# Rework of the kernel's tail: rounding, transposed-activation copies, output adds and stores for the last row tiles shared out anew among ScalarE, VectorE, GpSimd and the sync queue

A Trainium2 kernel in raw Bass for eight cores, reviewed for correctness before it was run.

## The reference

~~~python
import numpy as np
import jax
import jax.numpy as jnp
def _softmax(x, axis=-1):
    return jax.nn.softmax(x, axis=axis)
def _gelu(x):
    return jax.nn.gelu(x, approximate=True)
def _silu(x):
    return jax.nn.silu(x)
def _sigmoid(x):
    return jax.nn.sigmoid(x)
def _layernorm(x, axis=-1, eps=1e-5):
    m = jnp.mean(x, axis=axis, keepdims=True)
    v = jnp.var(x, axis=axis, keepdims=True)
    return (x - m) / jnp.sqrt(v + eps)
def _scatter_add(tgt, idx, src, axis=0):
    return tgt.at[idx].add(src)
def _segment_sum(src, seg, n):
    return jax.ops.segment_sum(src, seg, n)
kernel_name = 'mk_seq_preln_d1_jaxref_1024_ff8b7b'
def setup_inputs(seed: int = 0):
    np.random.seed(seed)
    _w = jnp.asarray
    def _L0_attn_setup():
        import jax, jax.numpy as jnp
        import numpy as np
        D = 1024
        key = jax.random.key(seed)
        k0, k1, k2, k3 = jax.random.split(key, 4)
        x = jax.random.normal(k0, (4, 2048, D), dtype=jnp.float32)
        Wk = jax.random.normal(k1, (D, D), dtype=jnp.float32) * 0.02
        Wq = jax.random.normal(k2, (D, D), dtype=jnp.float32) * 0.02
        Wv = jax.random.normal(k3, (D, D), dtype=jnp.float32) * 0.02
        return {'x': x, 'Wk': Wk, 'Wq': Wq, 'Wv': Wv}
    _L0_attn_in = _L0_attn_setup()
    def _L0_ffn_setup():
        import jax, jax.numpy as jnp
        import numpy as np
        B, S, IN, OUT = (4, 8192, 1024, 1024)
        EPS = 1e-06
        def _xla_quantized_matmul(x2d, weight_q, weight_scale):
            amax = jnp.max(jnp.abs(x2d), axis=-1, keepdims=True)
            x_scale = jnp.maximum(amax, EPS) / 127.0
            x_q = jnp.clip(jnp.round(x2d / x_scale), -128, 127).astype(jnp.int8)
            acc = jax.lax.dot_general(x_q, weight_q, (((1,), (1,)), ((), ())), preferred_element_type=jnp.int32)
            return acc.astype(jnp.float32) * x_scale * weight_scale[None, :]
        key = jax.random.key(seed)
        k1, k2, k3, k4 = jax.random.split(key, 4)
        x = jax.random.normal(k1, (B, S, IN), dtype=jnp.float32)
        weight_q = jax.random.randint(k2, (OUT, IN), -128, 128, dtype=jnp.int32).astype(jnp.int8)
        weight_scale = jax.random.uniform(k3, (OUT,), dtype=jnp.float32, minval=0.001, maxval=0.01)
        bias = jax.random.normal(k4, (OUT,), dtype=jnp.float32) * 0.01
        return {'x': x, 'weight_q': weight_q, 'weight_scale': weight_scale, 'bias': bias}
    _L0_ffn_in = _L0_ffn_setup()
    _d = {
        "L0_attn_x": _L0_attn_in["x"],
        "L0_attn_Wk": _L0_attn_in["Wk"],
        "L0_attn_Wq": _L0_attn_in["Wq"],
        "L0_attn_Wv": _L0_attn_in["Wv"],
        "L0_ffn_weight_q": _L0_ffn_in["weight_q"],
        "L0_ffn_weight_scale": _L0_ffn_in["weight_scale"],
        "L0_ffn_bias": _L0_ffn_in["bias"],
    }
    _x0 = _d["L0_attn_x"]
    _d["L0_attn_x"] = jax.random.normal(jax.random.fold_in(jax.random.key(seed), 1), (8, 2048, 1024), dtype=_x0.dtype)
    del _x0
    return _d
def reference(L0_attn_x, L0_attn_Wk, L0_attn_Wq, L0_attn_Wv, L0_ffn_weight_q, L0_ffn_weight_scale, L0_ffn_bias):
    def _L0_attn_ref(x, Wk, Wq, Wv):
        import jax, jax.numpy as jnp
        import numpy as np
        D = 1024
        K = x @ Wk
        Q = x @ Wq
        V = x @ Wv
        N = Q.shape[-2]
        d = K.shape[-1]
        scores = jnp.einsum('bnd,bmd->bnm', Q, K) / jnp.sqrt(jnp.float32(d))
        causal = jnp.tril(jnp.ones((N, N), dtype=bool))
        scores = jnp.where(causal[None, :, :], scores, -jnp.inf)
        attn = jax.nn.softmax(scores, axis=-1)
        return attn @ V
    def _L0_ffn_ref(x, weight_q, weight_scale, bias):
        import jax, jax.numpy as jnp
        import numpy as np
        B, S, IN, OUT = (4, 8192, 1024, 1024)
        EPS = 1e-06
        def _xla_quantized_matmul(x2d, weight_q, weight_scale):
            amax = jnp.max(jnp.abs(x2d), axis=-1, keepdims=True)
            x_scale = jnp.maximum(amax, EPS) / 127.0
            x_q = jnp.clip(jnp.round(x2d / x_scale), -128, 127).astype(jnp.int8)
            acc = jax.lax.dot_general(x_q, weight_q, (((1,), (1,)), ((), ())), preferred_element_type=jnp.int32)
            return acc.astype(jnp.float32) * x_scale * weight_scale[None, :]
        orig_shape = x.shape
        x2d = x.reshape(-1, orig_shape[-1])
        out = _xla_quantized_matmul(x2d, weight_q, weight_scale)
        out = out.reshape(*orig_shape[:-1], out.shape[-1])
        out = out + bias
        return out
    x = L0_attn_x
    x = x + _L0_attn_ref(_layernorm(x, axis=-1), L0_attn_Wk, L0_attn_Wq, L0_attn_Wv)
    x = x + _L0_ffn_ref(_layernorm(x, axis=-1), L0_ffn_weight_q, L0_ffn_weight_scale, L0_ffn_bias)
    return x
~~~

## The kernel before

This version passed the check below.

~~~python
import numpy as np
import ml_dtypes
from contextlib import ExitStack
import concourse.bass as bass
import concourse.mybir as mybir
from concourse.bass_utils import run_bass_kernel_spmd
F32 = mybir.dt.float32
BF16 = mybir.dt.bfloat16
I8 = mybir.dt.int8
AF = mybir.ActivationFunctionType
ALU = mybir.AluOpType
AX = mybir.AxisListType
S, D = 2048, 1024
NT = S // 128
KC = D // 128
C_RND = 12582912.0
NEG_MASK = -1.0e30
LN_EPS = 1e-5
Q_EPS = 1e-6
NQB = 6
NV = 2 * NT
NM = 2 * KC
NQ = 2 * KC
NF = 2 * KC
FPT = 4
NX = 6
NT0 = 4
NTA = 6
ORDER = [t for z in range(NT // 2) for t in (NT - 1 - z, z)]
LAGA = 2
LAG = 4
LATE = NT - LAG - 1
NTP = NT - 2
SEMS = (
    "d_ident", "d_wqt", "d_mask", "d_wsb", "d_bb",
    "d_wv0", "d_wv1", "d_wv2", "d_wv3", "d_wv4", "d_wv5", "d_wv6", "d_wv7", "d_wq0", "d_wq1", "d_wq2", "d_wq3",
    "d_wk0", "d_wk1", "d_wk2", "d_wk3",
    "d_x0", "d_x1", "d_x2", "d_x3", "d_x4", "d_x5",
    "d_xr0", "d_xr1", "d_y0", "d_y1", "d_AT0", "d_AT1", "d_xqT0", "d_xqT1",
    "s_eps", "s_bn", "s_stat", "s_ln", "s_rstd", "s_xn",
    "s_trx", "s_xnT0", "s_xnT", "s_grp", "s_evV", "s_evW", "s_evF0", "s_evF",
    "s_sc", "s_max", "s_bias", "s_exp", "s_lsum", "s_linv",
    "s_av", "s_x1", "s_x1b",
    "s_bn2", "s_stat2", "s_negm2", "s_ln2", "s_rstd2", "s_nmr2", "s_xn1",
    "s_amax", "s_xsc", "s_inv", "s_xqf", "s_rnd", "s_trq", "s_xqT",
    "s_ffn", "s_t2", "s_out", "s_outl", "s_cst",
)
def build_nc():
    nc = bass.Bass("TRN2", target_bir_lowering=False,
                   dynamic_dma_scratch_size=8192)
    x_h = nc.dram_tensor("x", [S, D], F32, kind="ExternalInput").ap()
    wqT_h = nc.dram_tensor("wqT", [D, D], F32, kind="ExternalInput").ap()
    wkT_h = nc.dram_tensor("wkT", [D, D], F32, kind="ExternalInput").ap()
    wv_h = nc.dram_tensor("wv", [D, D], F32, kind="ExternalInput").ap()
    wqt_h = nc.dram_tensor("wqt", [D, D], I8, kind="ExternalInput").ap()
    wsb_h = nc.dram_tensor("wsb", [128, D], F32, kind="ExternalInput").ap()
    bb_h = nc.dram_tensor("bb", [128, D], F32, kind="ExternalInput").ap()
    mask_h = nc.dram_tensor("mask", [128, 128], BF16, kind="ExternalInput").ap()
    ident_h = nc.dram_tensor("ident", [128, 128], BF16, kind="ExternalInput").ap()
    y_h = nc.dram_tensor("y", [S, D], F32, kind="ExternalOutput").ap()
    off = [(nc.sbuf_base + 31) & ~31]
    def at(name, shape, dtype):
        nbytes = int(np.prod(shape[1:])) * mybir.dt.size(dtype)
        nbytes = (nbytes + 31) & ~31
        h = nc.alloc_sbuf_tensor_at(name, shape, dtype, offset=off[0])
        off[0] += nbytes
        return h
    ident = at("ident_sb", [128, 128], BF16)
    mask = at("mask_sb", [128, 128], BF16)
    st1 = [at(f"st1_{i}", [128, 32], F32) for i in range(4)]
    eps = at("eps", [128, 8], F32)
    st3 = [at(f"st3_{i}", [128, 32], F32) for i in range(6)]
    wsb = at("wsb_sb", [128, D], F32)
    bb = at("bb_sb", [128, D], F32)
    xr = [at(f"xr{i}", [128, D], F32) for i in range(2)]
    xnT = at("xnT", [128, KC * S], BF16)
    Vt = at("Vt", [128, NT * D], BF16)
    R = off[0]
    wqTs = at("wqT_sb", [128, KC * D], BF16)
    wkTs = at("wkT_sb", [128, KC * D], BF16)
    off[0] = R
    QT = at("QT", [128, KC * S], BF16)
    R = off[0]
    wvs = at("wv_sb", [128, KC * D], BF16)
    off[0] = R
    wqt = at("wqt_sb", [128, KC * D], BF16)
    Wm = at("Wm", [128, KC * D], BF16)
    R = off[0]
    xbuf = [at(f"xbuf{i}", [128, D], F32) for i in range(NX)]
    xnbuf = [at(f"xnbuf{i}", [128, D], BF16) for i in range(3)]
    p12_top = off[0]
    off[0] = R
    A_sb = [at(f"A_sb{i}", [128, S], BF16) for i in range(2)]
    AT_sb = [at(f"AT_sb{i}", [128, NT, 128], BF16) for i in range(2)]
    x1 = [at(f"x1_{i}", [128, D], F32) for i in range(2)]
    x1b = [at(f"x1b{i}", [128, D], F32) for i in range(4)]
    xn1 = at("xn1", [128, D], F32)
    xqf = at("xqf", [128, D], F32)
    xq = [at(f"xq{i}", [128, D], BF16) for i in range(2)]
    xqT = [at(f"xqT{i}", [128, KC, 128], BF16) for i in range(2)]
    t2 = at("t2", [128, D], F32)
    outf = [at(f"outf{i}", [128, D], F32) for i in range(2)]
    top = max(off[0], p12_top)
    assert top <= nc.sbuf_top, f"SBUF overflow: {top} > {nc.sbuf_top}"
    nc.sbuf_base = top
    psBF = nc.alloc_psum_tensor("psBF", [128, 2048], BF16)
    psF1 = nc.alloc_psum_tensor("psF1", [128, 1024], F32)
    psF2 = nc.alloc_psum_tensor("psF2", [128, 1024], F32)
    psF3 = nc.alloc_psum_tensor("psF3", [128, 1024], F32)
    def psT(par):
        return psBF[:, par * 1024:(par + 1) * 1024]
    def psQ(b):
        t_ = (psF1, psF2, psF3)[b // 2]
        return t_[:, (b % 2) * 512:(b % 2 + 1) * 512]
    psS = (psF1, psF2)
    psMM = psF3
    psFF = psBF[:].bitcast(F32)
    psTQ = [psMM[:].bitcast(BF16)[:, 0:1024], psMM[:].bitcast(BF16)[:, 1024:2048]]
    def psFFN(j, sl):
        t_ = {LATE + 1: psF2[:], LATE + 2: psF1[:], NT - 1: psMM[:]}.get(j, psFF)
        return t_[:, sl * 512:(sl + 1) * 512]
    def xn1_of(h):
        return xn1[:] if h < NT - 1 else A_sb[0][:].bitcast(F32)
    def xqf_of(h):
        return xqf[:] if h < NT - 1 else A_sb[1][:].bitcast(F32)
    def x1b_of(h):
        return x1b[h % 4] if h < NT - 1 else xr[(NT - 2) % 2]
    def t2_of(j):
        if j in (LATE + 1, NT - 1):
            return AT_sb[1][:].rearrange("p c r -> p (c r)").bitcast(F32)
        return xn1[:] if j == LATE + 2 else t2[:]
    def xqT_of(j):
        return AT_sb[0][:, 0:KC, :] if j == NTP - 1 else xqT[j % 2][:]
    groups = [("v", t, sl) for sl in range(2) for t in range(NT0)]
    groups += [("v", t, sl) for t in range(NT0, NT) for sl in range(2)]
    groups += [("m", ac, sl) for sl in range(2) for ac in range(KC)]
    groups += [("q", c, b4) for b4 in (3, 0, 2, 1) for c in range(KC)]
    def grp_dst(kind, c, b4):
        if kind == "v":
            return Vt[:, c * D + b4 * 512: c * D + (b4 + 1) * 512]
        if kind == "m":
            return Wm[:, c * D + b4 * 512: c * D + (b4 + 1) * 512]
        return QT[:, c * S + b4 * 512: c * S + (b4 + 1) * 512]
    def grp_ops(kind, c, b4, kc):
        if kind == "v":
            return (xnT[:, kc * S + c * 128: kc * S + (c + 1) * 128],
                    wvs[:, (b4 * KC + kc) * 512: (b4 * KC + kc + 1) * 512])
        if kind == "m":
            return (wqTs[:, kc * D + c * 128: kc * D + (c + 1) * 128],
                    wkTs[:, kc * D + b4 * 512: kc * D + (b4 + 1) * 512])
        return (Wm[:, kc * D + c * 128: kc * D + (c + 1) * 128],
                xnT[:, kc * S + b4 * 512: kc * S + (b4 + 1) * 512])
    def halves(i):
        nch = ORDER[i] + 1
        return [(lo, min(lo + 8, nch)) for lo in range(0, nch, 8)]
    def nhalf(i):
        return sum(len(halves(n)) for n in range(i + 1))
    def half_left(i, k):
        for n in range(i - 1, -1, -1):
            if len(halves(n)) > k:
                return nhalf(n - 1) + k + 1
        return 0
    def wide(i):
        return sum(len(halves(n)) == 2 for n in range(i + 1))
    with ExitStack() as ctx:
        e = ctx.enter_context
        sem = {s: e(nc.semaphore(s)) for s in SEMS}
        def wait(eng, name, n):
            if n > 0:
                eng.wait_ge(sem[name], n)
        def wait_x(eng, t):
            eng.wait_ge(sem[f"d_x{t % NX}"], 16 * (t // NX + 1))
        def sync_program(sy):
            sy.dma_start(ident[:], ident_h).then_inc(sem["d_ident"], 16)
            for t in range(NT):
                if t in (4, 5):
                    sy.wait_ge(sem[f"d_wv{(4, 6)[t - 4]}"], 16)
                if t >= NX:
                    sy.wait_ge(sem["s_xn"], t - NX + 1)
                sy.dma_start(xbuf[t % NX][:], x_h[t * 128:(t + 1) * 128, :]).then_inc(
                    sem[f"d_x{t % NX}"], 16)
            sy.wait_ge(sem["d_wk3"], 16)
            sy.dma_start(mask[:], mask_h).then_inc(sem["d_mask"], 16)
            sy.dma_start(wsb[:], wsb_h).then_inc(sem["d_wsb"], 16)
            sy.dma_start(bb[:], bb_h).then_inc(sem["d_bb"], 16)
            for it in range(NT + LAG + 1):
                i, r, m, j = it, it - 1, it - LAGA - 1, it - LAG - 1
                if 0 <= r < NT:
                    tr = ORDER[r]
                    if r >= 2:
                        sy.wait_ge(sem["s_x1"], 2 * (r - 1))
                    sy.dma_start(xr[r % 2][:], x_h[tr * 128:(tr + 1) * 128, :]).then_inc(
                        sem[f"d_xr{r % 2}"], 16)
                if 0 <= m < NTP:
                    sy.wait_ge(sem["s_rnd"], m + 1)
                    if m == NTP - 1:
                        sy.wait_ge(sem["s_av"], 2 * (NT - 1))
                    elif m >= 2:
                        sy.wait_ge(sem["s_ffn"], 2 * (m - 1))
                    sy.dma_start_transpose(xqT_of(m), xq[m % 2][:]).then_inc(
                        sem[f"d_xqT{m % 2}"], 16)
                if 0 <= j < NTP:
                    tj = ORDER[j]
                    sy.wait_ge(sem["s_out"], j + 1)
                    sy.dma_start(y_h[tj * 128:(tj + 1) * 128, :], outf[j % 2][:]).then_inc(
                        sem[f"d_y{j % 2}"], 16)
                if i < NT:
                    nch = ORDER[i] + 1
                    sy.wait_ge(sem["s_exp"], nhalf(i))
                    if i >= 2:
                        sy.wait_ge(sem["s_av"], 2 * (i - 1))
                    sy.dma_start_transpose(AT_sb[i % 2][:, 0:nch, :],
                                           A_sb[i % 2][:, 0:nch * 128]).then_inc(
                        sem[f"d_AT{i % 2}"], 16)
            for j in range(NTP, NT):
                tj = ORDER[j]
                for sl in range(2):
                    cols = slice(sl * 512, (sl + 1) * 512)
                    sy.wait_ge(sem["s_outl"], 2 * (j - NTP) + sl + 1)
                    sy.dma_start(y_h[tj * 128:(tj + 1) * 128, cols],
                                 t2_of(j)[:, cols]).then_inc(sem[f"d_y{j % 2}"], 16)
            sy.wait_ge(sem["d_y0"], 16 * (NTP // 2 + 2))
            sy.wait_ge(sem["d_y1"], 16 * (NTP // 2 + 2))
        def gpsimd_program(g):
            def load_pair(w_sb, w_dram, p, name):
                g.dma_start(
                    w_sb[:, 2 * p * D:(2 * p + 2) * D].rearrange("p (c d) -> p c d", d=D),
                    w_dram[p * 256:(p + 1) * 256, :].rearrange("(c p) d -> p c d", p=128)
                ).then_inc(sem[name], 16)
            for p in range(8):
                g.dma_start(wvs[:, p * D:(p + 1) * D],
                            wv_h[p * 128:(p + 1) * 128, :]).then_inc(sem[f"d_wv{p}"], 16)
            wait_x(g, NT0 + 1)
            for p in range(4):
                load_pair(wqTs, wqT_h, p, f"d_wq{p}")
                load_pair(wkTs, wkT_h, p, f"d_wk{p}")
            g.wait_ge(sem["s_grp"], NV)
            g.dma_start(wqt[:].rearrange("p (c d) -> p c d", d=D),
                        wqt_h.rearrange("(c p) d -> p c d", p=128)).then_inc(sem["d_wqt"], 16)
            g.wait_ge(sem["d_bb"], 16)
            def add_bias(h):
                g.wait_ge(sem["s_x1"], 2 * (h + 1))
                if 4 <= h < NT - 1:
                    g.wait_ge(sem["s_out"], h - 3)
                g.tensor_add(x1b_of(h)[:], x1[h % 2][:], bb[:]).then_inc(sem["s_x1b"], 1)
            def add_out(j):
                g.wait_ge(sem["s_t2"], 2 * (j + 1))
                g.wait_ge(sem["s_x1b"], j + 1)
                if j >= 2:
                    g.wait_ge(sem[f"d_y{j % 2}"], 16 * (j // 2))
                g.tensor_add(outf[j % 2][:], t2_of(j), x1b_of(j)[:]).then_inc(sem["s_out"], 1)
            for i in range(LAGA, NT):
                add_bias(i - LAGA)
                if 0 <= i - LAG < LATE:
                    add_out(i - LAG)
            add_bias(NT - 2)
            add_bias(NT - 1)
            g.wait_ge(sem["s_rnd"], NT)
            for j in range(LATE, NTP):
                add_out(j)
        def tensor_program(te):
            def transposes(t):
                te.wait_ge(sem["s_xn"], t + 1)
                wait(te, "s_xnT0", min(t - 1, NTA))
                wait(te, "s_xnT", t - 1 - NTA)
                for c in range(KC):
                    ins = te.transpose(psT(t % 2)[:, c * 128:(c + 1) * 128],
                                       xnbuf[t % 3][:, c * 128:(c + 1) * 128], ident[:])
                ins.then_inc(sem["s_trx"], 1)
            def bank_free(g):
                if g >= NQB:
                    if g - NQB < NV:
                        te.wait_ge(sem["s_evV"], g - NQB + 1)
                    else:
                        te.wait_ge(sem["s_evW"], g - NQB - NV + 1)
            def group(g):
                bank_free(g)
                for kc in range(KC):
                    lhsT, rhs = grp_ops(*groups[g], kc)
                    ins = te.matmul(psQ(g % NQB), lhsT, rhs, start=(kc == 0),
                                    stop=(kc == KC - 1))
                ins.then_inc(sem["s_grp"], 1)
            def six_groups(g0, names):
                for kc in range(KC):
                    if kc % 2 == 0:
                        for name in names:
                            te.wait_ge(sem[f"{name}{kc // 2}"], 16)
                    for g in range(g0, g0 + NQB):
                        if kc == 0:
                            bank_free(g)
                        lhsT, rhs = grp_ops(*groups[g], kc)
                        ins = te.matmul(psQ(g % NQB), lhsT, rhs, start=(kc == 0),
                                        stop=(kc == KC - 1))
                        if kc == KC - 1:
                            ins.then_inc(sem["s_grp"], 1)
            def idle_turns(n):
                for _ in range(n):
                    te.matmul(psQ(NQB - 1)[:, 0:128], ident[:], ident[:], start=True, stop=True)
            def first_values(sl, q, tiles):
                te.wait_ge(sem[f"d_wv{sl * 4 + q}"], 16)
                for t in tiles:
                    te.wait_ge(sem["s_xnT0"], t + 1)
                    g = sl * NT0 + t
                    if q == 0:
                        bank_free(g)
                    for kc in (2 * q, 2 * q + 1):
                        lhsT, rhs = grp_ops("v", t, sl, kc)
                        ins = te.matmul(psQ(g % NQB), lhsT, rhs, start=(kc == 0),
                                        stop=(kc == KC - 1))
                    if q == 3:
                        ins.then_inc(sem["s_grp"], 1)
            te.wait_ge(sem["d_ident"], 16)
            idle_turns(75)
            transposes(0)
            idle_turns(16)
            first_values(0, 0, (0,))
            idle_turns(18)
            first_values(0, 1, (0,))
            transposes(1)
            idle_turns(15)
            first_values(0, 0, (1,))
            first_values(0, 1, (1,))
            idle_turns(8)
            transposes(2)
            first_values(0, 2, (0, 1))
            first_values(0, 3, (0, 1))
            for q in range(4):
                first_values(0, q, (2,))
            transposes(3)
            first_values(1, 0, (0, 1, 2))
            first_values(1, 1, (0, 1, 2))
            for q in range(4):
                first_values(0, q, (3,))
            first_values(1, 0, (3,))
            first_values(1, 1, (3,))
            first_values(1, 2, (0, 1, 2, 3))
            first_values(1, 3, (0, 1))
            transposes(4)
            first_values(1, 3, (2, 3))
            for t in range(NT0, NT):
                if t < NTA:
                    te.wait_ge(sem["s_xnT0"], t + 1)
                else:
                    te.wait_ge(sem["s_xnT"], t + 1 - NTA)
                group(2 * t)
                if t + 1 < NT:
                    transposes(t + 1)
                group(2 * t + 1)
            six_groups(NV, ["d_wq", "d_wk"])
            for g in range(NV + NQB, NV + NM):
                group(g)
            te.wait_ge(sem["s_evW"], NM // 2)
            for g in range(NV + NM, NV + NM + NQ):
                if g == NV + NM + KC // 2:
                    te.wait_ge(sem["s_evW"], NM)
                group(g)
            def late_queries(f):
                if 2 <= f < FPT + 2:
                    te.wait_ge(sem["s_evF0"], f - 1)
                elif f >= 2:
                    te.wait_ge(sem["s_evF"], f - 1 - FPT)
                for kc in range(KC):
                    lhsT, rhs = grp_ops(*groups[NV + NM + NQ + f], kc)
                    ins = te.matmul(psFF[:, (f % 2) * 512:(f % 2 + 1) * 512], lhsT, rhs,
                                    start=(kc == 0), stop=(kc == KC - 1))
                ins.then_inc(sem["s_grp"], 1)
            def scores(i):
                ti = ORDER[i]
                for k, (lo, hi) in enumerate(halves(i)):
                    if i == 0:
                        te.wait_ge(sem["s_evW"], NM + NQ - 2 + 2 * k)
                    wait(te, "s_exp", half_left(i, k))
                    nb = (hi - lo) * 128
                    for kc in range(KC):
                        for b in range(0, nb, 512):
                            n = min(512, nb - b)
                            masked = lo + (b + n) // 128 == ti + 1
                            c0 = kc * S + lo * 128 + b
                            ins = te.matmul(psS[k][:, b:b + n],
                                            QT[:, kc * S + ti * 128: kc * S + (ti + 1) * 128],
                                            xnT[:, c0:c0 + n], start=(kc == 0),
                                            stop=(kc == KC - 1 and not masked))
                    if hi == ti + 1:
                        ins = te.matmul(psS[k][:, nb - 128:nb], ident[:], mask[:],
                                        start=False, stop=True)
                    ins.then_inc(sem["s_sc"], 1)
            def attend(h):
                nch = ORDER[h] + 1
                te.wait_ge(sem[f"d_AT{h % 2}"], 16 * (h // 2 + 1))
                for sl in range(2):
                    wait(te, "s_x1", 2 * (h - 1) + sl + 1)
                    for jj in range(nch):
                        ins = te.matmul(psMM[:, sl * 512:(sl + 1) * 512],
                                        AT_sb[h % 2][:, jj, :],
                                        Vt[:, jj * D + sl * 512: jj * D + (sl + 1) * 512],
                                        start=(jj == 0), stop=(jj == nch - 1))
                    ins.then_inc(sem["s_av"], 1)
            def feed_forward(j, sl, kcs=range(KC)):
                if kcs[0] == 0:
                    if j < NTP:
                        te.wait_ge(sem[f"d_xqT{j % 2}"], 16 * (j // 2 + 1))
                    else:
                        te.wait_ge(sem["s_xqT"], j - NTP + 1)
                    if j <= LATE:
                        wait(te, "s_t2", 2 * (j - 1) + sl + 1)
                    elif j == NTP:
                        te.wait_ge(sem["s_t2"], 2 * LATE + sl + 1)
                    elif j < NTP:
                        te.wait_ge(sem["s_exp"], nhalf(NT - 1))
                for kc in kcs:
                    ins = te.matmul(psFFN(j, sl), xqT_of(j)[:, kc, :],
                                    wqt[:, kc * D + sl * 512: kc * D + (sl + 1) * 512],
                                    start=(kc == 0), stop=(kc == KC - 1))
                if kcs[-1] == KC - 1:
                    ins.then_inc(sem["s_ffn"], 1)
            def transpose_q(j):
                te.wait_ge(sem["s_x1"], 2 * NT)
                te.wait_ge(sem["s_rnd"], j + 1)
                for c in range(KC):
                    ins = te.transpose(psTQ[j - NTP][:, c * 128:(c + 1) * 128],
                                       xq[j % 2][:, c * 128:(c + 1) * 128], ident[:])
                ins.then_inc(sem["s_trq"], 1)
            te.wait_ge(sem["d_mask"], 16)
            te.wait_ge(sem["d_wqt"], 16)
            for i in range(NT):
                h, j = i - LAGA, i - LAG
                scores(i)
                if h >= 0:
                    attend(h)
                for f in range(i * FPT, min((i + 1) * FPT, NF)):
                    late_queries(f)
                if j == 0:
                    te.wait_ge(sem["s_evF"], NF - FPT)
                if 0 <= j < LATE:
                    feed_forward(j, 0)
                    feed_forward(j, 1)
            feed_forward(LATE, 0)
            attend(NT - 2)
            attend(NT - 1)
            feed_forward(LATE, 1)
            feed_forward(NTP - 2, 0)
            feed_forward(NTP - 2, 1)
            feed_forward(NTP - 1, 0)
            feed_forward(NTP - 1, 1, range(0, KC // 2))
            transpose_q(NT - 2)
            feed_forward(NTP - 1, 1, range(KC // 2, KC))
            feed_forward(NT - 2, 0)
            transpose_q(NT - 1)
            feed_forward(NT - 2, 1)
            feed_forward(NT - 1, 0)
            feed_forward(NT - 1, 1)
        def vector_program(v):
            v.memset(eps[:, 0:1], LN_EPS).then_inc(sem["s_eps"], 1)
            v.memset(eps[:, 2:3], C_RND).then_inc(sem["s_cst"], 1)
            v.memset(eps[:, 3:4], -C_RND).then_inc(sem["s_cst"], 1)
            def stats(t):
                stt = st1[t % 4]
                wait_x(v, t)
                for k in range(2):
                    v.bn_stats(stt[:, 6 * k:6 * k + 6],
                               xbuf[t % NX][:, k * 512:(k + 1) * 512]).then_inc(sem["s_bn"], 1)
                v.wait_ge(sem["s_bn"], 2 * t + 2)
                v.bn_aggr(stt[:, 12:14], stt[:, 0:12]).then_inc(sem["s_stat"], 1)
            def normalize(t):
                stt = st1[t % 4]
                v.wait_ge(sem["s_rstd"], t + 1)
                wait(v, "s_trx", t - 2)
                v.tensor_scalar(xnbuf[t % 3][:], xbuf[t % NX][:], stt[:, 12:13], stt[:, 17:18],
                                ALU.subtract, ALU.mult).then_inc(sem["s_xn"], 1)
            def copy_out(t):
                v.wait_ge(sem["s_trx"], t + 1)
                v.tensor_copy(
                    xnT[:].rearrange("p (c s) -> p c s", s=S)[:, :, t * 128:(t + 1) * 128],
                    psBF[:].rearrange("p (q c u) -> p q c u", q=2, u=128)[:, t % 2]
                ).then_inc(sem["s_xnT"], 1)
            for t in range(NT):
                stats(t)
                if t > NTA:
                    copy_out(t - 1)
                normalize(t)
            copy_out(NT - 1)
            for n, (kind, c, b4) in enumerate(groups[NV:NV + NM + NQ]):
                v.wait_ge(sem["s_grp"], NV + n + 1)
                v.tensor_copy(grp_dst(kind, c, b4), psQ((NV + n) % NQB)).then_inc(sem["s_evW"], 1)
            def row_max(i):
                stt = st3[i % 6]
                hv = halves(i)
                for k, (lo, hi) in enumerate(hv):
                    v.wait_ge(sem["s_sc"], nhalf(i - 1) + k + 1)
                    v.reduce_max(stt[:, k:k + 1], psS[k][:, 0:(hi - lo) * 128],
                                 axis=AX.X).then_inc(sem["s_max"], 1)
                v.wait_ge(sem["s_max"], nhalf(i))
                if len(hv) == 2:
                    v.tensor_scalar(stt[:, 2:3], stt[:, 0:1], stt[:, 1:2], -1.0 / 32.0,
                                    ALU.max, ALU.mult).then_inc(sem["s_bias"], 1)
                else:
                    v.tensor_scalar(stt[:, 2:3], stt[:, 0:1], -1.0 / 32.0, None,
                                    ALU.mult).then_inc(sem["s_bias"], 1)
            def row_sum(i):
                stt = st3[i % 6]
                v.wait_ge(sem["s_exp"], nhalf(i))
                if len(halves(i)) == 2:
                    v.tensor_scalar(stt[:, 4:5], stt[:, 4:5], stt[:, 5:6], None,
                                    ALU.add).then_inc(sem["s_lsum"], 1)
                    v.wait_ge(sem["s_lsum"], wide(i))
                v.reciprocal(stt[:, 6:7], stt[:, 4:5]).then_inc(sem["s_linv"], 1)
            def round_rows(m):
                v.wait_ge(sem["s_xqf"], m + 1)
                if m >= 2:
                    v.wait_ge(sem[f"d_xqT{m % 2}"], 16 * (m // 2))
                v.tensor_scalar(xq[m % 2][:], xqf_of(m), C_RND, C_RND,
                                ALU.add, ALU.subtract).then_inc(sem["s_rnd"], 1)
            def residual(h, sls=(0, 1)):
                hst = st3[h % 6]
                v.wait_ge(sem[f"d_xr{h % 2}"], 16 * (h // 2 + 1))
                v.wait_ge(sem["s_linv"], h + 1)
                wait(v, "s_x1b", h - 1)
                wait(v, "s_xn1", h - 1)
                for sl in sls:
                    cols = slice(sl * 512, (sl + 1) * 512)
                    v.wait_ge(sem["s_av"], 2 * h + sl + 1)
                    v.scalar_tensor_tensor(x1[h % 2][:, cols], psMM[:, cols], hst[:, 6:7],
                                           xr[h % 2][:, cols], ALU.mult,
                                           ALU.add).then_inc(sem["s_x1"], 1)
            def residual_stats(h):
                hst = st3[h % 6]
                for sl in range(2):
                    v.wait_ge(sem["s_x1"], 2 * h + sl + 1)
                    v.bn_stats(hst[:, 8 + 6 * sl:14 + 6 * sl],
                               x1[h % 2][:, sl * 512:(sl + 1) * 512]).then_inc(sem["s_bn2"], 1)
                v.wait_ge(sem["s_bn2"], 2 * h + 2)
                v.bn_aggr(hst[:, 20:22], hst[:, 8:20]).then_inc(sem["s_stat2"], 1)
                v.wait_ge(sem["s_stat2"], h + 1)
                v.tensor_scalar(hst[:, 22:23], hst[:, 20:21], -1.0, None,
                                ALU.mult).then_inc(sem["s_negm2"], 1)
            def scale_out(j, sl):
                cols = slice(sl * 512, (sl + 1) * 512)
                v.wait_ge(sem["d_wsb"], 16)
                if j <= LATE:
                    wait(v, "s_out", j)
                elif j == LATE + 1:
                    v.wait_ge(sem["s_av"], 2 * NT)
                elif j == LATE + 2:
                    v.wait_ge(sem["s_xqf"], NT - 1)
                else:
                    v.wait_ge(sem["s_out"], j - 2)
                v.wait_ge(sem["s_ffn"], 2 * j + sl + 1)
                v.scalar_tensor_tensor(t2_of(j)[:, cols], psFFN(j, sl), st3[j % 6][:, 27:28],
                                       wsb[:, cols], ALU.mult,
                                       ALU.mult).then_inc(sem["s_t2"], 1)
            def quant_scale(h):
                hst = st3[h % 6]
                v.wait_ge(sem["s_xn1"], h + 1)
                v.reduce_max(hst[:, 26:27], xn1_of(h), axis=AX.X,
                             apply_absolute_value=True).then_inc(sem["s_amax"], 1)
                v.wait_ge(sem["s_amax"], h + 1)
                v.tensor_scalar(hst[:, 27:28], hst[:, 26:27], Q_EPS, 1.0 / 127.0,
                                ALU.max, ALU.mult).then_inc(sem["s_xsc"], 1)
                v.wait_ge(sem["s_xsc"], h + 1)
                v.reciprocal(hst[:, 28:29], hst[:, 27:28]).then_inc(sem["s_inv"], 1)
            def add_last(j, sl):
                cols = slice(sl * 512, (sl + 1) * 512)
                v.wait_ge(sem["s_t2"], 2 * j + sl + 1)
                v.wait_ge(sem["s_x1b"], j + 1)
                v.tensor_add(t2_of(j)[:, cols], t2_of(j)[:, cols],
                             x1b_of(j)[:, cols]).then_inc(sem["s_outl"], 1)
            def copy_queries(f):
                v.wait_ge(sem["s_grp"], NV + NM + NQ + f + 1)
                v.tensor_copy(grp_dst(*groups[NV + NM + NQ + f]),
                              psFF[:, (f % 2) * 512:(f % 2 + 1) * 512]).then_inc(sem["s_evF0"], 1)
            for i in range(NT):
                h, m, j = i - LAGA, i - LAGA - 1, i - LAG
                row_max(i)
                if i == 0:
                    for f in range(FPT):
                        copy_queries(f)
                if m >= 0:
                    round_rows(m)
                if h >= 0:
                    residual(h)
                    residual_stats(h)
                row_sum(i)
                if 0 <= j < LATE:
                    scale_out(j, 0)
                    scale_out(j, 1)
                if 0 <= h < NT - LAGA - 1:
                    quant_scale(h)
            scale_out(LATE, 0)
            residual(NT - 2, (0,))
            quant_scale(NT - 3)
            residual(NT - 2, (1,))
            residual_stats(NT - 2)
            residual(NT - 1)
            residual_stats(NT - 1)
            quant_scale(NT - 2)
            scale_out(LATE, 1)
            quant_scale(NT - 1)
            round_rows(NT - 2)
            round_rows(NT - 1)
            for j in (LATE + 1, LATE + 2):
                scale_out(j, 0)
                scale_out(j, 1)
            for j in range(NTP, NT):
                for sl in range(2):
                    scale_out(j, sl)
                    add_last(j, sl)
        def scalar_program(s):
            s.wait_ge(sem["s_eps"], 1)
            s.activation(eps[:, 1:2], eps[:, 0:1], AF.Exp)
            def rstd(t):
                stt = st1[t % 4]
                s.wait_ge(sem["s_stat"], t + 1)
                s.activation(stt[:, 16:17], stt[:, 13:14], AF.Ln,
                             bias=eps[:, 0:1]).then_inc(sem["s_ln"], 1)
                s.wait_ge(sem["s_ln"], t + 1)
                s.activation(stt[:, 17:18], stt[:, 16:17], AF.Exp,
                             scale=-0.5).then_inc(sem["s_rstd"], 1)
            def copy_values(gs):
                for g in gs:
                    s.wait_ge(sem["s_grp"], g + 1)
                    s.copy(grp_dst(*groups[g]), psQ(g % NQB)).then_inc(sem["s_evV"], 1)
            def copy_out(t):
                s.wait_ge(sem["s_trx"], t + 1)
                s.copy(xnT[:].rearrange("p (c s) -> p c s", s=S)[:, :, t * 128:(t + 1) * 128],
                       psBF[:].rearrange("p (q c u) -> p q c u", q=2, u=128)[:, t % 2]
                       ).then_inc(sem["s_xnT0"], 1)
            for t in range(NT0):
                rstd(t)
                if t < NT0 - 1:
                    copy_out(t)
            copy_values((0, 1))
            copy_out(NT0 - 1)
            copy_values((2, 3))
            rstd(NT0)
            copy_values((4, 5))
            copy_out(NT0)
            rstd(NT0 + 1)
            copy_values((6, 7))
            copy_out(NT0 + 1)
            rstd(NT0 + 2)
            for t in range(NT0, NT):
                copy_values((2 * t, 2 * t + 1))
                if t + 3 < NT:
                    rstd(t + 3)
            def scale_rows(m):
                s.wait_ge(sem["s_inv"], m + 1)
                if m < NT - 1:
                    wait(s, "s_rnd", m)
                else:
                    s.wait_ge(sem["d_AT1"], 16 * (NT // 2))
                s.activation(xqf_of(m), xn1_of(m), AF.Identity,
                             scale=st3[m % 6][:, 28:29]).then_inc(sem["s_xqf"], 1)
            def scale_round(m):
                s.wait_ge(sem["s_inv"], m + 1)
                s.wait_ge(sem["s_cst"], 2)
                s.wait_ge(sem["s_rnd"], m)
                s.activation(xqf_of(m), xn1_of(m), AF.Identity, scale=st3[m % 6][:, 28:29],
                             bias=eps[:, 2:3]).then_inc(sem["s_xqf"], 1)
                s.wait_ge(sem["s_xqf"], m + 1)
                s.wait_ge(sem[f"d_xqT{m % 2}"], 16 * (m // 2))
                s.activation(xq[m % 2][:], xqf_of(m), AF.Identity,
                             bias=eps[:, 3:4]).then_inc(sem["s_rnd"], 1)
            def exps(i):
                stt = st3[i % 6]
                s.wait_ge(sem["s_bias"], i + 1)
                if i >= 2:
                    s.wait_ge(sem[f"d_AT{i % 2}"], 16 * (i // 2))
                for k, (lo, hi) in enumerate(halves(i)):
                    s.activation(A_sb[i % 2][:, lo * 128:hi * 128], psS[k][:, 0:(hi - lo) * 128],
                                 AF.Exp, scale=1.0 / 32.0, bias=stt[:, 2:3],
                                 accum_out=stt[:, 4 + k:5 + k]).then_inc(sem["s_exp"], 1)
            def normalize2(h):
                hst = st3[h % 6]
                s.wait_ge(sem["s_stat2"], h + 1)
                s.activation(hst[:, 23:24], hst[:, 21:22], AF.Ln,
                             bias=eps[:, 0:1]).then_inc(sem["s_ln2"], 1)
                s.wait_ge(sem["s_ln2"], h + 1)
                s.activation(hst[:, 24:25], hst[:, 23:24], AF.Exp,
                             scale=-0.5).then_inc(sem["s_rstd2"], 1)
                s.wait_ge(sem["s_rstd2"], h + 1)
                s.wait_ge(sem["s_negm2"], h + 1)
                s.activation(hst[:, 25:26], hst[:, 22:23], AF.Identity,
                             scale=hst[:, 24:25]).then_inc(sem["s_nmr2"], 1)
                s.wait_ge(sem["s_nmr2"], h + 1)
                if h < NT - 1:
                    wait(s, "s_xqf", h)
                else:
                    s.wait_ge(sem["d_AT0"], 16 * (NT // 2))
                s.activation(xn1_of(h), x1[h % 2][:], AF.Identity, scale=hst[:, 24:25],
                             bias=hst[:, 25:26]).then_inc(sem["s_xn1"], 1)
            def copy_queries(f):
                s.wait_ge(sem["s_grp"], NV + NM + NQ + f + 1)
                s.copy(grp_dst(*groups[NV + NM + NQ + f]),
                       psFF[:, (f % 2) * 512:(f % 2 + 1) * 512]).then_inc(sem["s_evF"], 1)
            def copy_xqt(j):
                s.wait_ge(sem["s_trq"], j - NTP + 1)
                s.wait_ge(sem["s_ffn"], 2 * (j - 1) if j % 2 == NTP % 2 else 2 * (LATE + 1))
                s.copy(xqT[j % 2][:].rearrange("p c r -> p (c r)"),
                       psTQ[j - NTP]).then_inc(sem["s_xqT"], 1)
            for i in range(NT):
                h, m = i - LAGA, i - LAGA - 1
                if m >= 0:
                    scale_rows(m)
                exps(i)
                late = range(i * FPT, min((i + 1) * FPT, NF)) if i > 0 else ()
                for f in late[:FPT // 2]:
                    copy_queries(f)
                if h >= 0:
                    normalize2(h)
                for f in late[FPT // 2:]:
                    copy_queries(f)
            scale_round(NT - 3)
            normalize2(NT - 2)
            normalize2(NT - 1)
            scale_rows(NT - 2)
            scale_rows(NT - 1)
            copy_xqt(NT - 2)
            copy_xqt(NT - 1)
        block = e(nc.Block())
        block.sync(sync_program)
        block.gpsimd(gpsimd_program)
        block.tensor(tensor_program)
        block.vector(vector_program)
        block.scalar(scalar_program)
    return nc
_NC_CACHE = None
def _get_nc():
    global _NC_CACHE
    if _NC_CACHE is None:
        _NC_CACHE = build_nc()
    return _NC_CACHE
def kernel(L0_attn_x, L0_attn_Wk, L0_attn_Wq, L0_attn_Wv,
           L0_ffn_weight_q, L0_ffn_weight_scale, L0_ffn_bias):
    x = np.ascontiguousarray(np.asarray(L0_attn_x, dtype=np.float32))
    wkT = np.ascontiguousarray(np.asarray(L0_attn_Wk, dtype=np.float32).T)
    wqT = np.ascontiguousarray(np.asarray(L0_attn_Wq, dtype=np.float32).T)
    wv = np.ascontiguousarray(np.asarray(L0_attn_Wv, dtype=np.float32).reshape(
        4, 2, 128, 2, 512).transpose(3, 0, 2, 1, 4).reshape(D, D))
    wqt = np.ascontiguousarray(np.asarray(L0_ffn_weight_q).T)
    wsb = np.ascontiguousarray(np.broadcast_to(
        np.asarray(L0_ffn_weight_scale, dtype=np.float32)[None, :], (128, D)))
    bb = np.ascontiguousarray(np.broadcast_to(
        np.asarray(L0_ffn_bias, dtype=np.float32)[None, :], (128, D)))
    r = np.arange(128)
    mask = np.where(r[:, None] >= r[None, :], 0.0, NEG_MASK).astype(ml_dtypes.bfloat16)
    ident = np.eye(128).astype(ml_dtypes.bfloat16)
    nc = _get_nc()
    in_maps = [dict(x=x[b], wqT=wqT, wkT=wkT, wv=wv, wqt=wqt,
                    wsb=wsb, bb=bb, mask=mask, ident=ident) for b in range(8)]
    res = run_bass_kernel_spmd(nc, in_maps, core_ids=list(range(8)))
    out = np.stack([np.asarray(res.results[b]["y"]) for b in range(8)], axis=0)
    return out.astype(np.float32)
~~~

## The change

The change shortens the tail after the main loop. ScalarE now scales and rounds the last three row tiles itself through `scale_round`, while the copy of tile 14's transposed rows out of PSUM goes to VectorE and tile 15's copy stays on ScalarE with its own semaphore `s_xqTl`. GpSimd also adds and stages tile 14's output, so only the last tile is added on VectorE and stored in two halves. `quant_scale` is split into `abs_max` and `scales`, so that a residual half can run between them.

~~~diff
--- before.py
+++ after.py
@@ -41,9 +41,9 @@
     "s_trx", "s_xnT0", "s_xnT", "s_grp", "s_evV", "s_evW", "s_evF0", "s_evF",
     "s_sc", "s_max", "s_bias", "s_exp", "s_lsum", "s_linv",
     "s_av", "s_x1", "s_x1b",
     "s_bn2", "s_stat2", "s_negm2", "s_ln2", "s_rstd2", "s_nmr2", "s_xn1",
-    "s_amax", "s_xsc", "s_inv", "s_xqf", "s_rnd", "s_trq", "s_xqT",
+    "s_amax", "s_xsc", "s_inv", "s_xqf", "s_rnd", "s_trq", "s_xqT", "s_xqTl",
     "s_ffn", "s_t2", "s_out", "s_outl", "s_cst",
 )
 def build_nc():
     nc = bass.Bass("TRN2", target_bir_lowering=False,
@@ -198,9 +198,9 @@
                     elif m >= 2:
                         sy.wait_ge(sem["s_ffn"], 2 * (m - 1))
                     sy.dma_start_transpose(xqT_of(m), xq[m % 2][:]).then_inc(
                         sem[f"d_xqT{m % 2}"], 16)
-                if 0 <= j < NTP:
+                if 0 <= j < NT - 1:
                     tj = ORDER[j]
                     sy.wait_ge(sem["s_out"], j + 1)
                     sy.dma_start(y_h[tj * 128:(tj + 1) * 128, :], outf[j % 2][:]).then_inc(
                         sem[f"d_y{j % 2}"], 16)
@@ -211,17 +211,16 @@
                         sy.wait_ge(sem["s_av"], 2 * (i - 1))
                     sy.dma_start_transpose(AT_sb[i % 2][:, 0:nch, :],
                                            A_sb[i % 2][:, 0:nch * 128]).then_inc(
                         sem[f"d_AT{i % 2}"], 16)
-            for j in range(NTP, NT):
-                tj = ORDER[j]
-                for sl in range(2):
-                    cols = slice(sl * 512, (sl + 1) * 512)
-                    sy.wait_ge(sem["s_outl"], 2 * (j - NTP) + sl + 1)
-                    sy.dma_start(y_h[tj * 128:(tj + 1) * 128, cols],
-                                 t2_of(j)[:, cols]).then_inc(sem[f"d_y{j % 2}"], 16)
-            sy.wait_ge(sem["d_y0"], 16 * (NTP // 2 + 2))
-            sy.wait_ge(sem["d_y1"], 16 * (NTP // 2 + 2))
+            tj = ORDER[NT - 1]
+            for sl in range(2):
+                cols = slice(sl * 512, (sl + 1) * 512)
+                sy.wait_ge(sem["s_outl"], sl + 1)
+                sy.dma_start(y_h[tj * 128:(tj + 1) * 128, cols],
+                             t2_of(NT - 1)[:, cols]).then_inc(sem[f"d_y{(NT - 1) % 2}"], 16)
+            sy.wait_ge(sem["d_y0"], 16 * (NT // 2))
+            sy.wait_ge(sem["d_y1"], 16 * (NT // 2 + 1))
         def gpsimd_program(g):
             def load_pair(w_sb, w_dram, p, name):
                 g.dma_start(
                     w_sb[:, 2 * p * D:(2 * p + 2) * D].rearrange("p (c d) -> p c d", d=D),
@@ -254,10 +253,9 @@
                 if 0 <= i - LAG < LATE:
                     add_out(i - LAG)
             add_bias(NT - 2)
             add_bias(NT - 1)
-            g.wait_ge(sem["s_rnd"], NT)
-            for j in range(LATE, NTP):
+            for j in range(LATE, NT - 1):
                 add_out(j)
         def tensor_program(te):
             def transposes(t):
                 te.wait_ge(sem["s_xn"], t + 1)
@@ -399,9 +397,9 @@
                 if kcs[0] == 0:
                     if j < NTP:
                         te.wait_ge(sem[f"d_xqT{j % 2}"], 16 * (j // 2 + 1))
                     else:
-                        te.wait_ge(sem["s_xqT"], j - NTP + 1)
+                        te.wait_ge(sem["s_xqT" if j == NTP else "s_xqTl"], 1)
                     if j <= LATE:
                         wait(te, "s_t2", 2 * (j - 1) + sl + 1)
                     elif j == NTP:
                         te.wait_ge(sem["s_t2"], 2 * LATE + sl + 1)
@@ -547,19 +545,24 @@
                 v.wait_ge(sem["s_ffn"], 2 * j + sl + 1)
                 v.scalar_tensor_tensor(t2_of(j)[:, cols], psFFN(j, sl), st3[j % 6][:, 27:28],
                                        wsb[:, cols], ALU.mult,
                                        ALU.mult).then_inc(sem["s_t2"], 1)
-            def quant_scale(h):
+            def abs_max(h):
+                v.wait_ge(sem["s_xn1"], h + 1)
+                v.reduce_max(st3[h % 6][:, 26:27], xn1_of(h), axis=AX.X,
+                             apply_absolute_value=True).then_inc(sem["s_amax"], 1)
+            def scales(h):
                 hst = st3[h % 6]
-                v.wait_ge(sem["s_xn1"], h + 1)
-                v.reduce_max(hst[:, 26:27], xn1_of(h), axis=AX.X,
-                             apply_absolute_value=True).then_inc(sem["s_amax"], 1)
                 v.wait_ge(sem["s_amax"], h + 1)
                 v.tensor_scalar(hst[:, 27:28], hst[:, 26:27], Q_EPS, 1.0 / 127.0,
                                 ALU.max, ALU.mult).then_inc(sem["s_xsc"], 1)
                 v.wait_ge(sem["s_xsc"], h + 1)
                 v.reciprocal(hst[:, 28:29], hst[:, 27:28]).then_inc(sem["s_inv"], 1)
-            def add_last(j, sl):
+            def quant_scale(h):
+                abs_max(h)
+                scales(h)
+            def add_last(sl):
+                j = NT - 1
                 cols = slice(sl * 512, (sl + 1) * 512)
                 v.wait_ge(sem["s_t2"], 2 * j + sl + 1)
                 v.wait_ge(sem["s_x1b"], j + 1)
                 v.tensor_add(t2_of(j)[:, cols], t2_of(j)[:, cols],
@@ -586,25 +589,28 @@
                 if 0 <= h < NT - LAGA - 1:
                     quant_scale(h)
             scale_out(LATE, 0)
             residual(NT - 2, (0,))
-            quant_scale(NT - 3)
+            abs_max(NT - 3)
             residual(NT - 2, (1,))
+            scales(NT - 3)
             residual_stats(NT - 2)
             residual(NT - 1)
             residual_stats(NT - 1)
             quant_scale(NT - 2)
             scale_out(LATE, 1)
             quant_scale(NT - 1)
-            round_rows(NT - 2)
-            round_rows(NT - 1)
-            for j in (LATE + 1, LATE + 2):
+            scale_out(LATE + 1, 0)
+            v.wait_ge(sem["s_trq"], 1)
+            v.wait_ge(sem["s_ffn"], 2 * (NT - 3))
+            v.tensor_copy(xqT_of(NT - 2).rearrange("p c r -> p (c r)"),
+                          psTQ[0]).then_inc(sem["s_xqT"], 1)
+            scale_out(LATE + 1, 1)
+            for j in (LATE + 2, NT - 2, NT - 1):
                 scale_out(j, 0)
                 scale_out(j, 1)
-            for j in range(NTP, NT):
-                for sl in range(2):
-                    scale_out(j, sl)
-                    add_last(j, sl)
+            add_last(0)
+            add_last(1)
         def scalar_program(s):
             s.wait_ge(sem["s_eps"], 1)
             s.activation(eps[:, 1:2], eps[:, 0:1], AF.Exp)
             def rstd(t):
@@ -643,22 +649,21 @@
                 if t + 3 < NT:
                     rstd(t + 3)
             def scale_rows(m):
                 s.wait_ge(sem["s_inv"], m + 1)
-                if m < NT - 1:
-                    wait(s, "s_rnd", m)
-                else:
-                    s.wait_ge(sem["d_AT1"], 16 * (NT // 2))
+                wait(s, "s_rnd", m)
                 s.activation(xqf_of(m), xn1_of(m), AF.Identity,
                              scale=st3[m % 6][:, 28:29]).then_inc(sem["s_xqf"], 1)
             def scale_round(m):
                 s.wait_ge(sem["s_inv"], m + 1)
                 s.wait_ge(sem["s_cst"], 2)
                 s.wait_ge(sem["s_rnd"], m)
+                if m == NT - 1:
+                    s.wait_ge(sem["d_AT1"], 16 * (NT // 2))
                 s.activation(xqf_of(m), xn1_of(m), AF.Identity, scale=st3[m % 6][:, 28:29],
                              bias=eps[:, 2:3]).then_inc(sem["s_xqf"], 1)
                 s.wait_ge(sem["s_xqf"], m + 1)
-                s.wait_ge(sem[f"d_xqT{m % 2}"], 16 * (m // 2))
+                s.wait_ge(sem[f"d_xqT{m % 2}"], 16 * (min(m, NTP) // 2 + (m == NT - 1)))
                 s.activation(xq[m % 2][:], xqf_of(m), AF.Identity,
                              bias=eps[:, 3:4]).then_inc(sem["s_rnd"], 1)
             def exps(i):
                 stt = st3[i % 6]
@@ -691,13 +696,8 @@
             def copy_queries(f):
                 s.wait_ge(sem["s_grp"], NV + NM + NQ + f + 1)
                 s.copy(grp_dst(*groups[NV + NM + NQ + f]),
                        psFF[:, (f % 2) * 512:(f % 2 + 1) * 512]).then_inc(sem["s_evF"], 1)
-            def copy_xqt(j):
-                s.wait_ge(sem["s_trq"], j - NTP + 1)
-                s.wait_ge(sem["s_ffn"], 2 * (j - 1) if j % 2 == NTP % 2 else 2 * (LATE + 1))
-                s.copy(xqT[j % 2][:].rearrange("p c r -> p (c r)"),
-                       psTQ[j - NTP]).then_inc(sem["s_xqT"], 1)
             for i in range(NT):
                 h, m = i - LAGA, i - LAGA - 1
                 if m >= 0:
                     scale_rows(m)
@@ -711,12 +711,14 @@
                     copy_queries(f)
             scale_round(NT - 3)
             normalize2(NT - 2)
             normalize2(NT - 1)
-            scale_rows(NT - 2)
-            scale_rows(NT - 1)
-            copy_xqt(NT - 2)
-            copy_xqt(NT - 1)
+            scale_round(NT - 2)
+            scale_round(NT - 1)
+            s.wait_ge(sem["s_trq"], 2)
+            s.wait_ge(sem["s_ffn"], 2 * (LATE + 1))
+            s.copy(xqT_of(NT - 1).rearrange("p c r -> p (c r)"),
+                   psTQ[1]).then_inc(sem["s_xqTl"], 1)
         block = e(nc.Block())
         block.sync(sync_program)
         block.gpsimd(gpsimd_program)
         block.tensor(tensor_program)
~~~

## The check

The check is the build for the chip, then a run in the instruction-level simulator with its race detector on. The run must end, and the outputs must be finite and agree with the reference within bounds. The ways it can end:

A. it passes
B. a data race: two accesses to the same memory (SBUF, PSUM or DRAM) that nothing orders, a PSUM bank conflict among them
C. a semaphore race: a wait that different increments can meet, or an increment or clear that is not ordered with a wait and can change what the wait sees
D. deadlock or hang: instructions wait on each other for ever, whether the build finds the cycle, the simulator stops, or the run times out
E. NaN or inf turns up in an output or on the way
F. wrong values: finite, but they differ from the reference by more than the check allows
G. a read of memory that was never written or still holds another tile's data, or an access out of bounds
H. the build refuses the kernel: no space, an operand or instruction that the hardware rules do not allow, or a check of the builder such as low-precision accumulation
I. the chip stops the program with an error

## The review, before the run

Constants: NT=16, NTP=14, LATE=11. Tiles 0..13 have their quantized rows transposed by DMA, and tiles 14 and 15 by TensorE.

**Waits on `d_xqT0`/`d_xqT1` (least trusted).** The only increments come from `sy.dma_start_transpose(xqT_of(m), xq[m % 2][:])` under `if 0 <= m < NTP`. That gives m=0..13, so seven DMAs per parity and a final value of 112 on each semaphore.

`scale_round` now waits for `16 * (min(m, NTP) // 2 + (m == NT - 1))`:
- m=13: 16*6 = 96 on `d_xqT1`. Tiles 1,3,5,7,9,11 have been read. Correct.
- m=14: 16*7 = 112 on `d_xqT0`. Tiles 0..12 even. Correct.
- m=15: min(15,14)//2 = 7, plus 1, is 8, so 128 on `d_xqT1`. The last odd transpose is tile 13, and the semaphore stops at 112.

The old expression `m // 2` would give 7 here, which is exactly what reuse of `xq[1]` needs. No other instruction increments `d_xqT1`. `feed_forward(13)` confirms the maximum, since it waits for 16*(13//2+1) = 112.

The consequences run as follows:
- ScalarE issues the first activation of `scale_round(15)`, then blocks before writing `xq[1]`, so `s_rnd` stays at 15.
- TensorE finishes `feed_forward(14, 0)` and blocks in `transpose_q(15)` on `s_rnd >= 16`. `s_ffn` stays at 29.
- VectorE blocks in `scale_out(14, 1)` on `s_ffn >= 30`.
- GpSimd blocks in `add_out(14)` on `s_t2 >= 30`.
- Sync blocks on `s_out >= 15`.

No engine can free another. This is the unsatisfiable semaphore wait that the Trainium skill's "Debugging Trainium Hangs" lists first among kernel-level causes.

**Could a race show earlier? Checked:**
- `xqT[0]`, written by the new VectorE copy: `s_ffn >= 26` means `feed_forward(12)` has finished reading it, and `s_trq >= 1` covers the transpose. `feed_forward(14, 0)` waits for `s_xqT >= 1`. Safe.
- `psTQ[0]` and `psTQ[1]` lie in separate banks of `psMM`. `transpose_q` waits for `s_x1 >= 32`, so the residual reads are over. `feed_forward(15)` follows the `s_xqT` wait already made and its own `s_xqTl` wait. Safe.
- `xqf` between tiles 13 and 14: `s_rnd >= m` orders the reuse. For tile 15, `A_sb[1]` is guarded by `d_AT1 >= 128`, which is reached with eight odd attention transposes.
- `xn1`, used as `t2_of(13)`: guarded by `s_xqf >= 15`. VectorE's own read in `abs_max(14)` is covered by the `s_amax` wait in `scales(14)`.
- `t2` for tile 14: `s_out >= 12` follows `add_out(11)`. `AT_sb[1]` for tile 15: `s_out >= 13` follows `add_out(12)`.
- Removed GpSimd wait `s_rnd >= NT`: each `add_out` still waits for `s_t2`, `s_x1b` and the old store of `outf`, so no data ordering is lost.
- `s_rnd` has two incrementing engines, VectorE for 13 counts and then ScalarE. `scale_round(m)` waits for `s_rnd >= m`, so they are ordered.
- Final store counts: `d_y0` gets 8 DMAs and `d_y1` gets 7+2 = 9. The waits 16*8 and 16*9 match.
- `add_bias(14)` needs `s_out >= 11`, which the loop supplies through `add_out(10)`.
- The rest of the tail order has no cycle: `s_trq >= 1` needs `scale_round(14)`, which needs only `quant_scale(14)`, issued earlier on VectorE.

**Numerics.** The fused scale plus `C_RND`, then `-C_RND`, was already used for tile 13. Extending it to tiles 14 and 15 adds no new risk. Shapes and dtypes of the copies equal the former ones, and the two-byte PSUM source is only read.

**Build.** One extra semaphore and no new SBUF allocation. Nothing new looks refusable.

Chances: A 2%, B 2%, C 1%, D 93%, E 0%, F 1%, G 0%, H 1%, I 0%.

Forecast: D.

## The result

The version deadlocked.

~~~text
DeadlockException: Deadlock detected!
simulate(): machine quiescent with 5 timeline(s) still parked — deadlock:
  core 0 I-2475: parked on SemWait { wait: SyncWait { sync_type: semaphore, id: 169, ant_name: Some("s_rnd"), wait_mode: sem_ge_imm, wait_value: Some(16), wait_reg: None }, receive_overhead_ns: 12 }
  core 0 I-276: parked on SemWait { wait: SyncWait { sync_type: semaphore, id: 175, ant_name: Some("s_out"), wait_mode: sem_ge_imm, wait_value: Some(15), wait_reg: None }, receive_overhead_ns: 0 }
  core 0 I-3370: parked on SemWait { wait: SyncWait { sync_type: semaphore, id: 173, ant_name: Some("s_ffn"), wait_mode: sem_ge_imm, wait_value: Some(30), wait_reg: None }, receive_overhead_ns: 11 }
  core 0 I-3825: parked on SemWait { wait: SyncWait { sync_type: semaphore, id: 134, ant_name: Some("d_xqT1"), wait_mode: sem_ge_imm, wait_value: Some(128), wait_reg: None }, receive_overhead_ns: 4 }
  core 0 I-403: parked on SemWait { wait: SyncWait { sync_type: semaphore, id: 174, ant_name: Some("s_t2"), wait_mode: sem_ge_imm, wait_value: Some(30), wait_reg: None }, receive_overhead_ns: 8 }
  Core 0: ACT is stuck at I-3825 (EventSemaphore, just before kernel.py:666): d_xqT1 (Sem134) is 112 and must be >= 128. Everything found on this core that adds to it has run; SP I-269 (DmaTransposeAnt, kernel.py:200) is the last in program order.
  Core 0: SP is stuck at I-276 (EventSemaphore, just before kernel.py:205): s_out (Sem175) is 14 and must be >= 15. PL I-406 (TensorTensor, kernel.py:250) would add 1, but comes 3 instructions after I-403, where PL is stuck.
  Core 0: PL is stuck at I-403 (EventSemaphore, just before kernel.py:250): s_t2 (Sem174) is 29 and must be >= 30. DVE I-3371 (TensorScalarPtr, kernel.py:546) would add 1, but comes 1 instruction after I-3370, where DVE is stuck; 2 more instructions would add to it.
  Core 0: DVE is stuck at I-3370 (EventSemaphore, just before kernel.py:546): s_ffn (Sem173) is 29 and must be >= 30. PE I-2493 (Matmult, kernel.py:409) would add 1, but comes 18 instructions after I-2475, where PE is stuck; 2 more instructions would add to it.
  Core 0: PE is stuck at I-2475 (EventSemaphore, just before kernel.py:418): s_rnd (Sem169) is 15 and must be >= 16. ACT I-3826 (Activation, kernel.py:666) would add 1, but comes 1 instruction after I-3825, where ACT is stuck.
~~~

## The repair

A later version passed the same check. Against the failing version:

~~~diff
--- before.py
+++ after.py
@@ -662,7 +662,7 @@
                 s.activation(xqf_of(m), xn1_of(m), AF.Identity, scale=st3[m % 6][:, 28:29],
                              bias=eps[:, 2:3]).then_inc(sem["s_xqf"], 1)
                 s.wait_ge(sem["s_xqf"], m + 1)
-                s.wait_ge(sem[f"d_xqT{m % 2}"], 16 * (min(m, NTP) // 2 + (m == NT - 1)))
+                s.wait_ge(sem[f"d_xqT{m % 2}"], 16 * (min(m, NTP) // 2))
                 s.activation(xq[m % 2][:], xqf_of(m), AF.Identity,
                              bias=eps[:, 3:4]).then_inc(sem["s_rnd"], 1)
             def exps(i):
~~~

## Why

**The fault.** In `scale_round`, the wait before `xq[m % 2]` is written became:

`s.wait_ge(sem[f"d_xqT{m % 2}"], 16 * (min(m, NTP) // 2 + (m == NT - 1)))`

With `NT` = 16 and `NTP` = 14, the three calls ask for these values:
- m = 13: 16 * 6 = 96 on `d_xqT1`.
- m = 14: 16 * 7 = 112 on `d_xqT0`.
- m = 15: 16 * (7 + 1) = 128 on `d_xqT1`.

The only increments of these semaphores come from `sy.dma_start_transpose(xqT_of(m), xq[m % 2][:])`, under `if 0 <= m < NTP`. The odd tiles are 1, 3, 5, 7, 9, 11 and 13, so there are seven transposes and a final value of 112. Tile 15 is transposed on TensorE by `transpose_q` and adds nothing to `d_xqT1`. The tool message says the same: `d_xqT1 (Sem134) is 112 and must be >= 128. Everything found on this core that adds to it has run`.

**The order of events.** The four other engines form a chain that ends at this wait. It is not a cycle.
- ScalarE: in `scale_round(15)` the wait on `d_xqT1` stands before the activation that would raise `s_rnd` to 16. VectorE made 13 of those increments (tiles 0 to 12) and ScalarE two (tiles 13 and 14), so `s_rnd` is 15.
- TensorE: `transpose_q(NT - 1)` stands after `feed_forward(NT - 2, 0)` and before `feed_forward(NT - 2, 1)`. It waits for `s_rnd` >= 16. `s_ffn` is therefore 2 * 14 + 1 = 29.
- VectorE: `scale_out(14, 1)` comes after `scale_out(14, 0)` and waits for `s_ffn` >= 30. `s_t2` is 29.
- GpSimd: `add_out(14)` waits for `s_t2` >= 30 before the add that would raise `s_out` from 14 to 15.
- Sync: the store of tile 14 waits for `s_out` >= 15.

ScalarE waits for an increment that no instruction in the program makes. Each other engine waits for an instruction that stands later on the engine before it in the list. The five parked waits in the message match these numbers.

**The repair.** One line changes: the term `(m == NT - 1)` is dropped, so m = 15 asks for 16 * 7 = 112. The value is reachable, and it is the right one. `xq[1]` is written for tile 15, and its last earlier reader by DMA is the transpose of tile 13, the seventh on `d_xqT1`. The full 112 means that this transpose has completed. The wait still protects the buffer, so this is a cure and not a silencing.

The `min(m, NTP)` that remains has no effect for the three tiles that call `scale_round`: the earlier expression `m // 2` also gives 6, 7 and 7. Restoring that expression would give the same waits (not run).

Nothing else in the changed area was touched by the repair: the new VectorE copy into `xqT_of(NT - 2)`, the `s_xqTl` semaphore, the split of `quant_scale`, the removed GpSimd wait on `s_rnd`, and the new store counts. The later version passed with all of them in place, so none of them needed a change to pass the check.

**Not settled.** The failing run stopped before the second half of tile 14's feed-forward, before tile 14's output add and store, and before tile 15's rounding, transpose, copy, feed-forward and split store. Only the passing run of the repaired version speaks for that stretch.

## On a chip

It would harm a chip too: the ScalarE wait asks for 128 on a semaphore that the program raises only to 112, so the kernel would hang until the runtime's timeout. This rests on the counts in the code and on the Trainium skill's page "Debugging Trainium Hangs", which names unsatisfiable semaphore waits as a cause of kernel hangs; no chip run is shown.

## The review in hindsight

The review named the cause and the right letter. The step that decided it was counting the producer side over all trips, "m=0..13, so seven DMAs per parity and a final value of 112 on each semaphore", and then evaluating the new wait for each of its three calls: "so 128 on `d_xqT1`. The last odd transpose is tile 13, and the semaphore stops at 112." The stuck values it listed for the other four engines, `s_rnd` 15, `s_ffn` 29, `s_t2` short of 30 and `s_out` short of 15, all agree with the tool.

One safe-line was argued too thinly: "`s_trq >= 1` needs `scale_round(14)`, which needs only `quant_scale(14)`". That call also waits for `s_cst`, for `s_rnd >= 14` (made by `scale_round(13)`) and for 112 on `d_xqT0`. The conclusion held: `s_ffn` at 29 shows that `feed_forward(14, 0)` ran, and that needs the copy which waits for `s_trq >= 1`.

## What to carry to other kernels

When a change rewrites a wait value as an expression of the tile number, evaluate it for every call and compare each result with the semaphore's highest value, counted from every increment in the program. Take special care where the last few tiles use another path, as here where the quantized rows of tiles 14 and 15 go through TensorE and add nothing to `d_xqT0` or `d_xqT1`. For a buffer that is used again, check that the value covers the last earlier reader counted on that semaphore, that no later DMA in flight on the same semaphore can fill the count early, and that readers counted on other semaphores are waited for too. When all engines are parked, follow each wait to the engine that should raise it, until one wait has no increment left or the waits close a cycle.
